# A change to a kernel

A Trainium2 kernel in raw Bass for eight cores. Each change is traced through the code before it is run; then its result is given, and at the end why.

## The inputs

From the reference program:

~~~python
kernel_name = 'mk_seq_postln_d1_jaxref_2048_223c92'
~~~

The reference program's inputs, by name, type and shape, before any split over the cores:

~~~text
L0_attn_x: float32 [4, 4096, 2048]
L0_attn_W_Q: float32 [2048, 1536]
L0_attn_W_K: float32 [2048, 1536]
L0_attn_W_V: float32 [2048, 1536]
L0_attn_W_O: float32 [1536, 2048]
L0_attn_FK0: float32 [1792, 32]
L0_attn_PK0: float32 [4, 8, 64]
L0_attn_FV0: float32 [1792, 32]
L0_attn_PV0: float32 [4, 8, 64]
L0_attn_FK1: float32 [1024, 64]
L0_attn_PK1: float32 [8, 8, 64]
L0_attn_FV1: float32 [1024, 64]
L0_attn_PV1: float32 [8, 8, 64]
L0_ffn_w_gate: float32 [2048, 8192]
L0_ffn_w_up: float32 [2048, 8192]
L0_ffn_w_down: float32 [8192, 2048]
~~~

## The kernel

This version passes the check below. Parts that the changes do not touch are left out, as marked.

~~~python
import numpy as np
import ml_dtypes
from collections import deque
from contextlib import ExitStack
import concourse.bass as bass
import concourse.mybir as mybir
from concourse.bass_utils import run_bass_kernel_spmd
F32 = mybir.dt.float32
BF16 = mybir.dt.bfloat16
U16 = mybir.dt.uint16
AF = mybir.ActivationFunctionType
ALU = mybir.AluOpType
D = 2048
T = 4096
NCK = 16
HPN = 12
FF = 8192
EPS = 1e-5
ORDER_A = (6, 7, 4, 5, 2, 3, 0, 1)
GA = []
for b_, L_ in enumerate(ORDER_A):
    if L_ % 2 == 0:
        GA += [(b_, "Q", i) for i in range(6)]
    GA += [(b_, "c", i) for i in range(2)] + [(b_, "K", i) for i in range(6)]
    GA += [(b_, "V", i) for i in range(8)]
NA = len(GA)
GA_OF = {g: n for n, g in enumerate(GA)}
UNITS = [(s, hp) for hp in range(6) for s in range(4)]
UNITS += [(s, hp) for hp in range(6, 12) for s in range(2)] + [(s, hp) for s in (2, 3) for hp in range(6, 12)]
UNIT_OF = {w: u for u, w in enumerate(UNITS)}
NU = len(UNITS)
FIRST = [0]
for s_, _ in UNITS:
    FIRST.append(FIRST[-1] + 8 * s_ + 5)
NSTEP = FIRST[-1]
STEP_UNIT = [u for u in range(NU) for _ in range(FIRST[u + 1] - FIRST[u])]
NTASK = 24
def task_of(u):
    return UNITS[u][1] if u < 36 else u - 24
def last_unit(a):
    return 4 * a + 3 if a < 6 else (2 * a + 13 if a < 12 else a + 24)
def pieces(n):
    s = UNITS[STEP_UNIT[n]][0]
    j = n - FIRST[STEP_UNIT[n]]
    if j < 8 * s:
        return ((j, 0, 512, 0),)
    own, oth = 8 * s, 8 * s + 4
    return (((own, 0, 512, 0),), ((oth, 0, 512, 0),),
            ((own + 1, 128, 384, 0), (own + 3, 384, 128, 384)),
            ((oth + 1, 128, 384, 0), (oth + 3, 384, 128, 384)),
            ((own + 2, 256, 256, 0), (oth + 2, 256, 256, 256)))[j - 8 * s]
def diagonal(n):
    d = n - FIRST[STEP_UNIT[n] + 1] + 5
    return d if d >= 0 else None
MASKED = []
for n_ in range(NSTEP):
    MASKED.append((MASKED[-1] if n_ else 0) + (diagonal(n_) is not None))
def wo_in(fm):
    return 2 if fm < 2 else (6 if fm < 8 else HPN)
WO_OFF = [0, 2048, 4096, 5888, 7680, 9472] + [11264 + 1024 * i for i in range(6)]
def wo_col(ho, fm):
    return WO_OFF[ho] + 128 * fm - (0 if ho < 2 else (256 if ho < 6 else 1024))
def n_atoms(item):
    return {"Q": 16, "K": 16, "V": 16, "wo": 0, "sum": 16, "ssq": 16}[item[0]] + (
        wo_in(item[2]) if item[0] == "wo" else 0)
LEAD = 100.0
def schedule(rate1=3.1, rate2=2.45, bonus=7.0):
    out, items = [], []
    base = deque()
    for tt in range(8):
        if tt % 2 == 0:
            base.extend(("Q", tt, i) for i in range(6))
        base.extend(("K", tt, i) for i in range(6))
        base.extend(("V", tt, i) for i in range(8))
    norms = deque()
    rows = deque()
    apps = deque()
    later = deque()
    resid = {}
    done = set()
    cur = [None, 0]
    now = [0]
    obq = deque(range(4))
    def emit(*w):
        out.append(w)
    def try_obload():
        while obq:
            s = obq[0]
            last = UNIT_OF[(s, 11)] if s < 3 else UNIT_OF[(3, 10)]
            if ("norm", last) not in done or ("V", 7, 7) not in done or (s == 3 and ("wo", 1, 15) not in done):
                return
            obq.popleft()
            emit("obload", s)
            later.append((now[0] + 24, s))
    def finished(it):
        done.add(it)
        kind = it[0]
        if it == ("Q", 6, 5):
            emit("woload", 0)
        if kind in "QKV" and it[2] == (7 if kind == "V" else 5):
            emit("store", kind, it[1])
        if it[:1] + it[2:] == ("V", 7):
            tt = it[1]
            if tt < 6:
                emit("xload", tt + 2)
            if tt == 6:
                emit("woload", 1)
            if tt == 7:
                emit("xres", 0)
                emit("xres", 1)
        if kind == "ssq":
            emit("rstd", it[1])
            if it[1] < 3:
                apps.append((now[0] + 2, "mr", it[1]))
                apps.extend((now[0] + 3 + 2 * fm, "app", it[1], fm) for fm in range(16))
            else:
                emit("mr", it[1])
        try_obload()
    def output(force=False):
        while later and (force or later[0][0] <= now[0]):
            s = later[0][1]
            if s >= 2 and (s not in resid or not (force or resid[s] + 24 <= now[0])):
                return
            later.popleft()
            base.extend(("wo", s, fm) for fm in range(16 if s < 3 else 8))
            if s < 3:
                base.extend((("sum", s), ("ssq", s)))
    def start():
        if base:
            cur[0] = base.popleft()
        else:
            return False
        cur[1] = 0
        items.append(cur[0])
        if cur[0][0] == "sum":
            for fm in range(4):
                emit("sq", cur[0][1], fm)
        return True
    def pump(q):
        while q > 0:
            if cur[0] is None and not start():
                return 0.0
            it = cur[0]
            emit("atom", len(items) - 1, cur[1])
            q -= 0.5 if it[0] == "V" and it[2] % 2 else 1.0
            if it[0] == "ssq" and cur[1] < 12:
                emit("sq", it[1], cur[1] + 4)
            cur[1] += 1
            if cur[1] == n_atoms(it):
                emit("evict", len(items) - 1)
                cur[0] = None
                finished(it)
        return q
    def until(what):
        while what not in done:
            pump(1.0)
    def late(force=False):
        while apps and (force or apps[0][0] <= now[0]):
            w = apps.popleft()
            emit(*w[1:])
            if w[1:] == ("app", 0, 15):
                emit("xres", 2)
                resid[2] = now[0]
            if w[1:] == ("app", 1, 15):
                emit("xres", 3)
                resid[3] = now[0]
            if w[1:] == ("app", 2, 15):
                emit("x1store", 2)
    def row(force=False):
        while rows and (force or rows[0][0] <= now[0]):
            u = rows.popleft()[1]
            emit("rows", u)
            emit("rstore", u)
            norms.append((now[0] + 10, u))
    def norm(force=False):
        while norms and (force or norms[0][0] <= now[0]):
            u = norms.popleft()[1]
            emit("norm", u)
            done.add(("norm", u))
            if u != NU - 1:
                emit("ostore", u)
            try_obload()
    def load(a):
        if a >= 6:
            until(("V", 2 * UNITS[last_unit(a)][0] + 1, 7))
        emit("load", a)
    def values(m):
        u = STEP_UNIT[m]
        if m == FIRST[u] and u > 0:
            pump(bonus)
        emit("av", m)
        if m == FIRST[u + 1] - 1:
            if u >= 3:
                while ("norm", u - 3) not in done:
                    row(True)
                    norm(True)
            emit("fo", u)
            rows.append((now[0] + 1, u))
            a = task_of(u)
            if last_unit(a) == u and a + 2 < NTASK:
                load(a + 2)
    load(0)
    load(1)
    pump(LEAD)
    credit = 0.0
    def mask(m):
        if diagonal(m) is not None:
            emit("mask", m)
    for n in range(0, NSTEP, 2):
        now[0] = n
        for m in (n, n + 1):
            emit("sc", m)
            emit("exp", m)
        if n:
            mask(n - 2)
            mask(n - 1)
        row()
        norm()
        late()
        output()
        rate = rate1 if ("V", 7, 7) not in done else rate2
        credit = pump(credit + 2 * rate)
        if n:
            values(n - 2)
            values(n - 1)
    late(True)
    mask(NSTEP - 2)
    mask(NSTEP - 1)
    values(NSTEP - 2)
    values(NSTEP - 1)
    while ("wo", 3, 7) not in done:
        now[0] += 1
        row()
        norm()
        output(True)
        pump(8.0)
        late(True)
    row(True)
    norm(True)
    base.extend(("wo", 3, fm) for fm in range(8, 16))
    base.extend((("sum", 3), ("ssq", 3)))
    until(("ssq", 3))
    return out, items
SCHED, ITEMS = schedule()
ITEM_OF = {it: i for i, it in enumerate(ITEMS)}
def build_program():
    nc = bass.Bass("TRN2", target_bir_lowering=False)
    st = ExitStack()
    E = st.enter_context
    dt = nc.dram_tensor
    xb = dt("xb", [8, 4, 128, 2048], F32, kind="ExternalInput").ap()
    w1q = dt("w1q", [128, 4608], F32, kind="ExternalInput").ap()
    w1k = dt("w1k", [128, 4608], F32, kind="ExternalInput").ap()
    w1v = dt("w1v", [128, 4608], F32, kind="ExternalInput").ap()
    w2q = dt("w2q", [6, 128, 2048], F32, kind="ExternalInput").ap()
    w2k = dt("w2k", [6, 128, 2048], F32, kind="ExternalInput").ap()
    w2v = dt("w2v", [6, 128, 2048], F32, kind="ExternalInput").ap()
    wf = dt("wf", [128, 1920], F32, kind="ExternalInput").ap()
    pb0 = dt("pb0", [64, 256], F32, kind="ExternalInput").ap()
    pb1 = dt("pb1", [128, 512], F32, kind="ExternalInput").ap()
    wo = dt("wo", [17, 128, 1024], F32, kind="ExternalInput").ap()
    wg = dt("wg", [64, 128, NCK * 128], F32, kind="ExternalInput").ap()
    wu = dt("wu", [64, 128, NCK * 128], F32, kind="ExternalInput").ap()
    wd = dt("wd", [16, 4, 128, 2048], F32, kind="ExternalInput").ap()
    msk = dt("msk", [128, 1536], BF16, kind="ExternalInput").ap()
    eyes = dt("eyes", [128, 256], BF16, kind="ExternalInput").ap()
    outT = dt("outT", [D, 2048], F32, kind="ExternalOutput").ap()
    kspill = dt("kspill", [HPN, 128, T], BF16, kind="Internal").ap()
    vspill = dt("vspill", [HPN, 128, 32 * 130], BF16, kind="Internal").ap()
    qspill = dt("qspill", [HPN, 128, 2048], BF16, kind="Internal").ap()
    ospill = dt("ospill", [4, HPN, 128, 512], BF16, kind="Internal").ap()
    rspill = dt("rspill", [NU, 1024], BF16, kind="Internal").ap()
    x1spill = dt("x1spill", [128, 16384], BF16, kind="Internal").ap()
    NCOL = 106208
    ar = E(nc.sbuf_tensor("ar", [128, NCOL], BF16))
    def A(off, cols, r0=0, rows=128):
        return ar[r0:r0 + rows, off:off + cols]
    w2v_o, w2k_o, w2q_o = 0, 12288, 24576
    xblk_o, st_o, ST = 36864, 53248, 10304
    psk_o, psv_o, psq_o = 73856, 80000, 86240
    e_o, fo_o, osp_o, sm_o, bc_o, msk_o = 89312, 94432, 97504, 99552, 101600, 104672
    w1q_o, w1k_o, w1v_o = st_o, st_o + 4608, st_o + 9216
    wf_o, pb0_o, pb1_o, cb_o = st_o + 13824, st_o + 15744, st_o + 16000, st_o + 16512
    wo_o, mom_o, sq_o, tmp1_o = 24576, 41984, 86240, 88288
    PSQ = (psq_o, e_o)
    OB = (0, 73856, 80000, 73856)
    XR = (45056, 16384)
    RC = 16384
    REG = (0, 16384, 32768, 63488, 79872)
    wring_o, NW = 53248, 5
    ab_o, s_o, mn_o = 49152, 96256, 98304
    sm32 = A(sm_o, 2048, rows=1).bitcast(F32)
    mean1 = E(nc.sbuf_tensor("mean1", [128, 128], BF16))
    eye = A(msk_o, 256)
    ps = E(nc.psum_tensor("ps", [128, 4096], F32))
    def bank(b, rows=128, cols=512, coff=0, r0=0):
        return ps[r0:r0 + rows, 512 * b + coff: 512 * b + coff + cols]
    def banks(b, n):
        return ps[:, b * 512:(b + n) * 512]
    S = lambda n: E(nc.semaphore(n))
    d_wq0, d_wq1, d_wf, d_wk, d_wv = S("d_wq0"), S("d_wq1"), S("d_wf"), S("d_wk"), S("d_wv")
    d_eye, d_wt2, d_mk, d_wo = S("d_eye"), [S("d_wt2%d" % i) for i in range(3)], S("d_mk"), S("d_wo")
    d_xp = [S("d_xp%d" % i) for i in range(3)]
    d_xb = [S("d_xb0"), S("d_xb1")]
    d_ks, d_vs, d_qs = [S("d_ks0"), S("d_ks1")], [S("d_vs0"), S("d_vs1")], [S("d_qs0"), S("d_qs1")]
    d_st = [S("d_st0"), S("d_st1")]
    d_os = [S("d_os%d" % i) for i in range(4)]
    d_rs, d_rl = [S("d_rs0"), S("d_rs1")], [S("d_rl%d" % i) for i in range(3)]
    d_ob, d_xr = [S("d_ob%d" % i) for i in range(4)], [S("d_xr0"), S("d_xr1")]
    d_w = [S("d_w%d" % i) for i in range(NW)]
    d_x1s = S("d_x1s")
    d_x1 = [S("d_x1%d" % i) for i in range(4)]
    d_so = [S("d_so0"), S("d_so1")]
    d_sl = [S("d_sl%d" % i) for i in range(4)]
    s_init, s_pg, s_ev = S("s_init"), S("s_pg"), S("s_ev")
    s_sc, s_exp, s_msk, s_av = S("s_sc"), S("s_exp"), S("s_msk"), S("s_av")
    s_fo, s_ln, s_rec, s_nm = S("s_fo"), S("s_ln"), S("s_rec"), S("s_nm")
    s_sq, s_ssq, s_mm, s_rs, s_t1, s_app = S("s_sq"), S("s_ssq"), S("s_mm"), S("s_rs"), S("s_t1"), S("s_app")
    s_dv, s_pc, s_si, s_h, s_hs = S("s_dv"), S("s_pc"), S("s_si"), S("s_h"), S("s_hs")
    s_r2, s_q2, s_st2, s_mom, s_ml = S("s_r2"), S("s_q2"), S("s_st2"), S("s_mom"), S("s_ml")
    s_t2, s_ap2, s_hl, s_xm = S("s_t2"), S("s_ap2"), S("s_hl"), S("s_xm")
    def f32(off, n):
        return A(off, 2 * n).bitcast(F32)
    def xblk(par):
        return A(xblk_o + par * 8192, 8192)
    def eslot(n):
        return A(e_o + (n % 5) * 1024, 1024)
    def fo(u):
        return A(fo_o + (u % 3) * 1024, 1024, rows=65)
    def rowb(u):
        return A(sm_o + (u % 2) * 1024, 1024, r0=32, rows=1)
    def bcast(u):
        return A(bc_o + (u % 3) * 1024, 1024, rows=64)
    def kslot(a, kt, hd):
        return A(st_o + (a % 2) * ST + kt * 128, 128, r0=64 * hd, rows=64)
    def vslot(a, kt, hd):
        return A(st_o + (a % 2) * ST + 4096 + kt * 130 + 65 * hd, 65)
    def qslot(u, hd):
        a = task_of(u)
        return A(st_o + (a % 2) * ST + 8256 + (512 * UNITS[u][0] if a < 12 else 0), 512, r0=64 * hd, rows=64)
    def psv(slot):
        return A(psv_o + slot * 3120, 3120)
    def c_buf(b, i):
        return A(cb_o + (b % 2) * 1024 + 512 * i, 512, rows=64 if i == 0 else 128)
    def xres(s, fm):
        return A(XR[s % 2] + fm * 512, 512)
    def sqs(s, fm):
        return A(sq_o + (fm % 4) * 512, 512)
    def ev_item(it):
        return NA + ITEM_OF[it] + 1
    def o_count(k, upto):
        return sum(1 for u in range(upto + 1) if u % 4 == k)
    def w1(base, i, kc):
        return A(base + kc * 256 + i * 128, 128) if i < 2 else A(base + 512 + kc * 512 + (i - 2) * 128, 128)
    def pe_first(t):
        for n, (b, kind, i) in enumerate(GA):
            L = ORDER_A[b]
            x_ = xblk(b % 2)
            g = bank(n % 8)
            def xc(kc, c0=0, w=512):
                return x_[:, kc * 512 + c0: kc * 512 + c0 + w]
            if b > 0 and (n == 0 or GA[n - 1][0] != b):
                t.wait_ge(d_xb[b % 2], 16 * ((b + 1) // 2 if b % 2 else b // 2))
            if n >= 8:
                t.wait_ge(s_ev, n - 7)
            if kind == "Q":
                if b == 0 and i == 0:
                    t.wait_ge(d_xp[0], 16)
                    t.wait_ge(d_wq0, 16)
                if b == 0 and i == 2:
                    t.wait_ge(d_xp[1], 32)
                    t.wait_ge(d_wq1, 16)
                nk = 2 if i < 2 else 8
                for kc in range(nk):
                    mm = t.matmul(g, w1(w1q_o, i, kc), xc(kc), start=(kc == 0), stop=(kc == nk - 1))
            elif kind == "c":
                if b == 0 and i == 0:
                    t.wait_ge(d_xp[2], 16)
                    t.wait_ge(d_wf, 48)
                lo, w, off = ((2, 64, wf_o), (8, 128, wf_o + 14 * 64))[i]
                for kc in range(lo, 16):
                    mm = t.matmul(bank(n % 8, rows=w), A(off + (kc - lo) * w, w), xc(kc),
                                  start=(kc == lo), stop=(kc == 15))
            elif kind == "K":
                if b == 0 and i == 0:
                    t.wait_ge(d_wk, 16)
                nk = 2 if i < 2 else 8
                for kc in range(nk - 1):
                    t.matmul(g, w1(w1k_o, i, kc), xc(kc), start=(kc == 0), stop=False)
                if i < 2:
                    t.wait_ge(s_ev, GA_OF[(b, "c", 0)] + 1)
                    t.matmul(g, A(pb0_o + i * 128, 128, rows=32), c_buf(b, 0)[0:32, :], start=False, stop=False)
                else:
                    t.wait_ge(s_ev, GA_OF[(b, "c", 1)] + 1)
                    t.matmul(g, A(pb1_o + (i - 2) * 128, 128, rows=64), c_buf(b, 1)[0:64, :],
                             start=False, stop=False)
                mm = t.matmul(g, w1(w1k_o, i, nk - 1), xc(nk - 1), start=False, stop=True)
            else:
                if b == 0 and i == 0:
                    t.wait_ge(d_wv, 16)
                ts, half = divmod(i, 2)
                nk, w = (2, 256) if half == 0 else (8, 512)
                off = w1v_o + 512 * half
                g = bank(n % 8, cols=w)
                for kc in range(nk - 1):
                    t.matmul(g, xc(kc, ts * 128, 128), A(off + kc * w, w), start=(kc == 0), stop=False)
                if half == 0:
                    t.matmul(g, c_buf(b, 0)[32:64, ts * 128:(ts + 1) * 128], A(pb0_o, 256, r0=32, rows=32),
                             start=False, stop=False, tile_position=(32, 0))
                else:
                    t.matmul(g, c_buf(b, 1)[64:128, ts * 128:(ts + 1) * 128], A(pb1_o, 512, r0=64, rows=64),
                             start=False, stop=False, tile_position=(64, 0))
                mm = t.matmul(g, xc(nk - 1, ts * 128, 128), A(off + (nk - 1) * w, w), start=False, stop=True)
            mm.then_inc(s_pg, 1)
    def values_out(slot, ts, h0, nh):
        return psv(slot).rearrange("p (h t j x) -> p h t j x", h=6, t=4, j=2)[:, h0:h0 + nh, ts, :, 0:64]
    def values_in(b, nh):
        return bank(b, cols=128 * nh).rearrange("p (h j x) -> p h j x", h=nh, j=2)
    def dve_first(v):
# ... lines 420 to 422 left out
        for n, (b, kind, i) in enumerate(GA):
# ... lines 424 to 428 left out
            elif kind == "c":
                ev = v.tensor_copy(c_buf(b, i), bank(n % 8, rows=64 if i == 0 else 128))
            elif kind == "K":
                if i == 0 and b >= 2:
# ... lines 433 to 440 left out
    def store_k(sy, slot, L, h0):
        sy.dma_start(out=kspill[h0:h0 + 6, :, L * 512:(L + 1) * 512].rearrange("h p x -> p h x"),
                     in_=A(psk_o + slot * 3072, 3072).rearrange("p (h x) -> p h x", h=6)).then_inc(d_ks[slot], 16)
    def store_v(sy, slot, L, h0):
        sy.dma_start(out=vspill[h0:h0 + 6, :, L * 520:(L + 1) * 520].rearrange("h p x -> p h x"),
                     in_=psv(slot).rearrange("p (h x) -> p h x", h=6)).then_inc(d_vs[slot], 16)
    def store_q(sy, slot, s, h0):
        sy.dma_start(out=qspill[h0:h0 + 6, :, s * 512:(s + 1) * 512].rearrange("h p x -> p h x"),
                     in_=A(PSQ[slot], 3072).rearrange("p (h x) -> p h x", h=6)).then_inc(d_qs[slot], 16)
    def sp_first(sy):
        sy.dma_start(out=A(msk_o, 1536), in_=msk).then_inc(d_mk, 16)
        for b, L in enumerate(ORDER_A):
            if L % 2 == 0:
                sy.wait_ge(s_ev, GA_OF[(b, "Q", 5)] + 1)
                store_q(sy, b // 2 % 2, L // 2, 0)
            sy.wait_ge(s_ev, GA_OF[(b, "K", 5)] + 1)
            store_k(sy, b % 2, L, 0)
            sy.wait_ge(s_ev, GA_OF[(b, "V", 7)] + 1)
            store_v(sy, b % 2, L, 0)
    def pool_first(p):
        def xpart(L, par, g0, g1):
            return p.dma_start(out=xblk(par)[:, g0 * 2048:g1 * 2048].rearrange("p (g n) -> p g n", g=g1 - g0),
                               in_=xb[L, g0:g1].rearrange("g p n -> p g n"))
# ... lines 464 to 469 left out
        p.dma_start(out=A(wf_o, 1920), in_=wf).then_inc(d_wf, 16)
        p.dma_start(out=A(pb0_o, 256, rows=64), in_=pb0).then_inc(d_wf, 16)
        p.dma_start(out=A(pb1_o, 512), in_=pb1).then_inc(d_wf, 16)
        p.dma_start(out=A(w1k_o, 4608), in_=w1k).then_inc(d_wk, 16)
# ... lines 474 to 482 left out
    def pe_attention(t):
        t.wait_ge(s_ev, NA)
        for what, *k in SCHED:
            if what == "sc":
                pe_scores(t, k[0])
            elif what == "av":
                pe_values(t, k[0])
            elif what == "atom":
                pe_atom(t, k[0], k[1])
    def pe_scores(t, n):
# ... lines 493 to 498 left out
        ps_ = pieces(n)
        for pi, (kt, q0, w, c0) in enumerate(ps_):
            for hd in range(2):
                mm = t.matmul(bank(2 * (n % 2) + hd, cols=w, coff=c0), kslot(a, kt, hd),
                              qslot(u, hd)[:, q0:q0 + w], start=True, stop=True, tile_position=(64 * hd, 0))
        mm.then_inc(s_sc, 1)
    def pe_values(t, n):
# ... lines 506 to 511 left out
        ps_ = pieces(n)
        for hd in range(2):
            for pi, (kt, q0, w, c0) in enumerate(ps_):
                mm = t.matmul(bank(6 + hd, rows=65, cols=w, coff=q0), vslot(task_of(u), kt, hd),
                              eslot(n)[:, hd * 512 + c0: hd * 512 + c0 + w], start=(n == FIRST[u]),
                              stop=(n == FIRST[u + 1] - 1 and pi == len(ps_) - 1))
        mm.then_inc(s_av, 1)
    def pe_atom(t, gi, j):
        it = ITEMS[gi]
# ... lines 521 to 560 left out
    def act_attention(a):
        a.wait_ge(d_qs[1], 32)
        for what, *k in SCHED:
            if what == "exp":
# ... lines 565 to 568 left out
                a.activation(eslot(n), banks(2 * (n % 2), 2), AF.Exp, scale=0.125).then_inc(s_exp, 1)
            elif what == "rows":
                u = k[0]
                a.wait_ge(s_fo, u + 1)
                if u > 0:
                    a.wait_ge(s_rec, u)
                a.activation(sm32, A(fo_o + (u % 3) * 1024, 1024, r0=64, rows=1), AF.Ln).then_inc(s_ln, 1)
                a.wait_ge(s_ln, u + 1)
                if u >= 2:
# ... lines 578 to 616 left out
    def dve_norm(v, u):
        if u == NU - 1:
            o = OB[3] + 11 * 512
        else:
            o = osp_o + (u % 4) * 512
            if u >= 4:
                v.wait_ge(d_os[u % 4], 16 * (u // 4))
        v.wait_ge(d_rl[u % 3], 16 * (u // 3 + 1))
        v.tensor_tensor(A(o, 512, rows=64), fo(u)[0:64, 0:512], bcast(u)[:, 0:512], ALU.mult)
        v.tensor_tensor(A(o, 512, r0=64, rows=64), fo(u)[0:64, 512:1024], bcast(u)[:, 512:1024],
                        ALU.mult).then_inc(s_nm, 1)
    def dve_mask(v, n):
        d = diagonal(n)
        kind = (0, 1, 0, 1, 2)[d]
        es = eslot(n).rearrange("p (h c x) -> p h c x", h=2, c=4)
        mk = A(msk_o + kind * 512, 512).rearrange("p (h c x) -> p h c x", h=2, c=2)
        v.wait_ge(s_exp, n + 1)
        if d < 2:
            es, mk = es[:, :, 0, :], mk[:, :, 0, :]
        elif d < 4:
            es = es[:, :, 0:4:3, :]
        else:
            es = es[:, :, 0:4:2, :]
        v.tensor_tensor(es, es, mk, ALU.mult).then_inc(s_msk, 1)
    def dve_evict(v, gi):
        it = ITEMS[gi]
        kind, b = it[0], 4 + gi % 2
        v.wait_ge(s_pg, NA + gi + 1)
        if kind == "Q":
            if it[2] == 0:
                v.wait_ge(d_qs[0], 16 * (2 + it[1] // 2))
            ev = v.tensor_copy(A(psq_o + it[2] * 512, 512), bank(b))
        elif kind == "K":
            if it[2] == 0:
                v.wait_ge(d_ks[it[1] % 2], 16 * (4 + it[1] // 2))
            ev = v.tensor_copy(A(psk_o + (it[1] % 2) * 3072 + it[2] * 512, 512), bank(b))
        elif kind == "V":
            if it[2] == 0:
                v.wait_ge(d_vs[it[1] % 2], 16 * (4 + it[1] // 2))
            h0, nh = (0, 4) if it[2] % 2 == 0 else (4, 2)
            ev = v.tensor_copy(values_out(it[1] % 2, it[2] // 2, h0, nh), values_in(b, nh))
        elif kind == "wo":
            _, s, fm = it
            if fm == 0:
                v.wait_ge(d_xr[s % 2], 16 * (s // 2 + 1))
            ev = v.tensor_tensor(xres(s, fm), bank(b), xres(s, fm), ALU.add)
        elif kind == "sum":
            s = it[1]
            if s > 0:
                v.wait_ge(s_app, 16 * s)
            v.tensor_copy(f32(mom_o, 512), bank(b)).then_inc(s_ev, 1)
            v.wait_ge(s_ev, ev_item(it))
            v.tensor_tensor(f32(mom_o + 1024, 512), f32(mom_o, 512), f32(mom_o, 512), ALU.mult).then_inc(s_mm, 1)
            return
        else:
            v.wait_ge(s_mm, 2 * it[1] + 1)
            ev = v.scalar_tensor_tensor(f32(mom_o + 1024, 512), bank(b), EPS, f32(mom_o + 1024, 512),
                                        ALU.add, ALU.subtract)
        ev.then_inc(s_ev, 1)
    def dve_app(v, s, fm):
        n = 16 * s + fm
        tmp = f32(tmp1_o, 512)
        if fm == 0:
            v.wait_ge(s_mm, 2 * s + 2)
        if n > 0:
            v.wait_ge(s_app, n)
        v.tensor_tensor(tmp, xres(s, fm), f32(mom_o + 2048, 512), ALU.mult).then_inc(s_t1, 1)
        v.wait_ge(s_t1, n + 1)
        dst = A(REG[0] + fm * 1024 + s * 512, 512) if s < 2 else xres(s, fm)
        v.tensor_tensor(dst, tmp, f32(mom_o, 512), ALU.subtract).then_inc(s_app, 1)
    def store_x1(sy, s):
        sy.wait_ge(s_app, 16 * (s + 1))
        sy.dma_start(out=x1spill.rearrange("p (f t) -> p f t", f=16)[:, :, (s - 2) * 512:(s - 1) * 512],
                     in_=A(XR[s % 2], 8192).rearrange("p (f t) -> p f t", f=16)).then_inc(d_x1s, 16)
    def sp_attention(sy):
        for what, *k in SCHED:
            if what == "store":
                kind, tt = k
                sy.wait_ge(s_ev, ev_item((kind, tt, 7 if kind == "V" else 5)))
                if kind == "Q":
                    store_q(sy, 0, tt // 2, 6)
                elif kind == "K":
                    store_k(sy, tt % 2, tt, 6)
                else:
                    store_v(sy, tt % 2, tt, 6)
            elif what == "load":
                sp_load(sy, k[0])
            elif what == "ostore":
                u = k[0]
                sy.wait_ge(s_nm, u + 1)
                sy.dma_start(out=ospill[UNITS[u][0], UNITS[u][1]], in_=A(osp_o + (u % 4) * 512, 512)
                             ).then_inc(d_os[u % 4], 16)
            elif what == "rstore":
                sp_rows(sy, k[0])
            elif what == "obload":
                sp_obload(sy, k[0])
            elif what == "x1store":
                store_x1(sy, k[0])
    def sp_rows(sy, u):
        sy.wait_ge(s_rec, u + 1)
        sy.dma_start(out=rspill[u:u + 1, :], in_=rowb(u)).then_inc(d_rs[u % 2], 16)
        sy.wait_ge(d_rs[u % 2], 16 * (u // 2 + 1))
        if u >= 3:
            sy.wait_ge(s_nm, u - 2)
        sy.dma_start(out=bcast(u), in_=rspill[u].partition_broadcast(64)).then_inc(d_rl[u % 3], 16)
    def sp_load(sy, a):
        o = st_o + (a % 2) * ST
        if a < 2:
            sy.wait_ge(s_pg, NA)
        else:
            sy.wait_ge(s_av, FIRST[last_unit(a - 2) + 1])
        if a < 6:
            hp, nt, q0, nq = a, 32, 0, 2048
            stores = 4
        else:
            s, hp = UNITS[last_unit(a)]
            nt, q0, nq = 8 * s + 8, 512 * s if s > 1 else 0, 512 if s > 1 else 1024
            stores = 4 + s + 1
        if a % 6 == 0:
            for par in range(2):
                sy.wait_ge(d_ks[par], 16 * stores)
                sy.wait_ge(d_vs[par], 16 * stores)
            sy.wait_ge(d_qs[0], 16 * (stores - 2))
            sy.wait_ge(d_qs[1], 32)
        sy.dma_start(out=A(o, nt * 128), in_=kspill[hp, :, 0:nt * 128]).then_inc(d_st[a % 2], 16)
        sy.dma_start(out=A(o + 8256, nq), in_=qspill[hp, :, q0:q0 + nq]).then_inc(d_st[a % 2], 16)
        sy.dma_start(out=A(o + 4096, nt * 130), in_=vspill[hp, :, 0:nt * 130]).then_inc(d_st[a % 2], 16)
    def sp_obload(sy, s):
        nh = 12 if s < 3 else 11
        last = UNIT_OF[(s, nh - 1)]
        for i in range(4):
            sy.wait_ge(d_os[i], 16 * o_count(i, last))
        if s == 0:
            sy.wait_ge(s_pg, ev_item(("V", 7, 7)))
        elif s == 1:
            for par in range(2):
                sy.wait_ge(d_ks[par], 16 * 8)
        elif s == 2:
            for par in range(2):
                sy.wait_ge(d_vs[par], 16 * 8)
        else:
            sy.wait_ge(s_pg, ev_item(("wo", 1, 15)))
        sy.dma_start(out=A(OB[s], 512 * nh).rearrange("p (h q) -> p h q", h=nh),
                     in_=ospill[s, 0:nh].rearrange("h p q -> p h q")).then_inc(d_ob[s], 16)
    def pool_attention(p):
        for what, *k in SCHED:
            if what == "xload":
                tt = k[0]
                p.wait_ge(s_pg, ev_item(("V", tt - 2, 7)))
                p.dma_start(out=xblk(tt % 2).rearrange("p (g n) -> p g n", g=4),
                            in_=xb[tt].rearrange("g p n -> p g n")).then_inc(d_xb[tt % 2], 16)
            elif what == "woload":
                g0, g1 = ((0, 11), (11, 17))[k[0]]
                p.wait_ge(s_pg, ev_item((("Q", 6, 5), ("V", 6, 7))[k[0]]))
                p.dma_start(out=A(wo_o + 1024 * g0, 1024 * (g1 - g0)).rearrange("p (g n) -> p g n", g=g1 - g0),
                            in_=wo[g0:g1].rearrange("g p n -> p g n")).then_inc(d_wo, 16)
            elif what == "xres":
                s = k[0]
                if s < 2:
                    p.wait_ge(s_pg, ev_item(("V", 7, 7)))
                else:
                    p.wait_ge(s_app, 16 * (s - 1))
                p.dma_start(out=A(XR[s % 2], 8192).rearrange("p (g n) -> p g n", g=4),
                            in_=xb[2 * s].rearrange("g p n -> p g n")).then_inc(d_xr[s % 2], 16)
        p.wait_ge(s_av, FIRST[last_unit(NTASK - 2) + 1])
    def x1f(blk, fm):
        return A(REG[blk] + fm * 1024, 1024)
    def hslot(blk, k):
        region = ((2, 3, 4, 1), (2, 3, 4, 0))[blk][k // 16]
        return A(REG[region] + (k % 16) * 1024, 1024)
    def wslot(p_):
        return A(wring_o + (p_ % NW) * 2048, 2048)
    def sqb(fm):
        return A(ab_o + (fm % 2) * 1024, 1024)
    def quarters(blk, fm):
        return (3, 0, 1, 2) if blk == 0 and fm == 15 else (0, 1, 2, 3)
    def moments(blk):
        base = REG[4] if blk == 0 else s_o
        return [f32(base + 2048 * i, 1024) for i in range(3)]
    def ostage(blk, fm):
        base = REG[4] + 6144 if blk == 0 else ab_o
        return f32(base + 2048 * (fm % 2), 1024)
    def pe_ffn(t):
        for blk in range(2):
# ... lines 801 to 850 left out
    def pe_stats(t, blk, fm):
        t.wait_ge(s_q2, 16 * blk + fm + 1)
        sq = sqb(fm)
        for i, src in enumerate((x1f(blk, fm), sq)):
            for th in range(2):
                mm = t.matmul(bank(4 + 2 * i + th), mean1[:, :], src[:, th * 512:(th + 1) * 512],
                              start=(fm == 0), stop=(fm == 15))
        mm.then_inc(s_st2, 1)
    def act_ffn(a):
        for blk in range(2):
            for k in range(64):
                K, p = 64 * blk + k, 192 * blk + 2 * k
                a.wait_ge(s_pc, p + 1)
                if K >= 2:
                    a.wait_ge(s_h, K - 1)
                a.activation(A(s_o + (k % 2) * 1024, 1024), banks(4 * (k % 2), 2),
                             AF.Silu).then_inc(s_si, 1)
                if blk == 1 and k == 0:
                    act_moments(a, 0)
        act_moments_last(a)
    def act_moments(a, blk):
        m_, v_, r_ = moments(blk)
        a.wait_ge(s_mom, 4 * blk + 3)
        a.activation(r_, v_, AF.Ln).then_inc(s_ml, 1)
        a.wait_ge(s_ml, 2 * blk + 1)
        a.activation(r_, r_, AF.Exp, scale=-0.5).then_inc(s_ml, 1)
    def dve_moments(v, blk):
        m_, v_, r_ = moments(blk)
        v.wait_ge(s_st2, 16 * (blk + 1))
        v.tensor_copy(m_, banks(4, 2)).then_inc(s_mom, 1)
        v.wait_ge(s_mom, 4 * blk + 1)
        v.tensor_tensor(v_, m_, m_, ALU.mult).then_inc(s_mom, 1)
        v.wait_ge(s_mom, 4 * blk + 2)
        v.scalar_tensor_tensor(v_, banks(6, 2), EPS, v_, ALU.add, ALU.subtract).then_inc(s_mom, 1)
        v.wait_ge(s_ml, 2 * blk + 2)
        v.tensor_tensor(m_, m_, r_, ALU.mult).then_inc(s_mom, 1)
        v.wait_ge(s_mom, 4 * blk + 4)
    def olast(fm):
        return f32(REG[4] + 2048 * (fm % 4), 1024)
    def mean_part(i):
        return A(REG[3] + 1024 * i, 1024)
    LASTB = (0, 2, 6, 4)
    def pe_last(t):
        for fm in range(16):
            b = LASTB[fm % 4]
            if fm == 0:
                t.wait_ge(d_eye, 16)
                t.wait_ge(s_hl, 2)
            if fm == 2:
                t.wait_ge(s_mom, 5)
            if fm >= 4:
                t.wait_ge(s_ap2, 16 + fm - 3)
            for th in range(2):
                cols = slice(th * 512, (th + 1) * 512)
                t.matmul(bank(b + th), eye[:, 0:128], x1f(1, fm)[:, cols], start=True, stop=False)
                t.matmul(bank(b + th), eye[:, 128:256], mean_part(0)[:, cols], start=False, stop=False)
                mm = t.matmul(bank(b + th), eye[:, 128:256], mean_part(1)[:, cols], start=False, stop=True)
            mm.then_inc(s_xm, 1)
    def act_moments_last(a):
        m_, v_, r_ = moments(1)
        a.wait_ge(s_st2, 32)
        a.activation(v_, banks(4, 2), AF.Square).then_inc(s_ml, 1)
        a.wait_ge(s_mom, 5)
        a.activation(r_, v_, AF.Ln).then_inc(s_ml, 1)
        a.wait_ge(s_ml, 4)
        a.activation(r_, r_, AF.Exp, scale=-0.5).then_inc(s_ml, 1)
    def dve_last(v):
        m_, v_, r_ = moments(1)
        v.wait_ge(s_ml, 3)
        v.scalar_tensor_tensor(v_, banks(6, 2), EPS, v_, ALU.add, ALU.subtract).then_inc(s_mom, 1)
        v.tensor_copy(mean_part(0), banks(4, 2)).then_inc(s_hl, 1)
        v.wait_ge(s_hl, 1)
        v.tensor_tensor(mean_part(1), banks(4, 2), mean_part(0), ALU.subtract).then_inc(s_hl, 1)
        v.wait_ge(s_ml, 5)
        for fm in range(16):
            if fm >= 4:
                v.wait_ge(d_sl[fm % 4], 16 * (fm // 4))
            v.wait_ge(s_xm, fm + 1)
            v.tensor_tensor(olast(fm), banks(LASTB[fm % 4], 2), r_, ALU.mult).then_inc(s_ap2, 1)
    def dve_apply(v, blk, fm):
        m_, v_, r_ = moments(blk)
        n = 16 * blk + fm
        xf, o = x1f(blk, fm), ostage(blk, fm)
        if n >= 2:
            v.wait_ge(d_so[fm % 2], 16 * (n // 2))
        v.tensor_tensor(o, xf, r_, ALU.mult).then_inc(s_t2, 1)
        v.wait_ge(s_t2, n + 1)
        v.tensor_tensor(o, o, m_, ALU.subtract).then_inc(s_ap2, 1)
    def dve_ffn(v, dv):
        for blk in range(2):
            for k in range(64):
                K, p = 64 * blk + k, 192 * blk + 2 * k
                i = k % 4
                if blk == 1 and k == 0:
                    dve_sums(v, 0, 15)
                if blk == 0 and k < 3:
                    for fm in range(*((0, 8), (8, 12), (12, 16))[k]):
                        dve_app(v, 3, fm)
                if blk == 0 and k == 3:
                    v.wait_ge(s_app, 64)
                    v.wait_ge(d_x1s, 16)
                v.wait_ge(s_si, K + 1)
                v.wait_ge(s_pc, p + 2)
                if blk == 1 and k == 32:
                    v.wait_ge(d_so[0], 128)
                    v.wait_ge(d_so[1], 128)
                if k == 48:
                    v.wait_ge(s_ap2, 16) if blk == 1 else v.wait_ge(d_x1s, 32)
                v.tensor_tensor(hslot(blk, k), banks(4 * (k % 2) + 2, 2), A(s_o + (k % 2) * 1024, 1024),
                                ALU.mult).then_inc(s_h, 1)
                if blk == 1 and k == 0:
                    dve_moments(v, 0)
                if blk == 1 and 2 <= k < 18:
                    dve_apply(v, 0, k - 2)
                if i < 3:
                    continue
                h = [hslot(blk, k - 3 + j) for j in range(4)]
                ab = [A(ab_o + j * 1024, 1024) for j in range(4)]
                m1, m2, n1, n2 = (A(mn_o + j * 1024, 1024) for j in range(4))
                v.wait_ge(s_h, K + 1)
                if K >= 4:
                    v.wait_ge(s_hs, K // 4)
                for j in range(4):
                    v.tensor_scalar(ab[j].bitcast(U16), h[j].bitcast(U16), 0x7fff, None, ALU.bitwise_and).then_inc(s_dv, 1)
                    dv += 1
                v.wait_ge(s_dv, dv)
                for o, x, y, op in ((m1, ab[0], ab[1], ALU.max), (m2, ab[2], ab[3], ALU.max),
                                    (n1, ab[0], ab[1], ALU.min), (n2, ab[2], ab[3], ALU.min)):
                    v.tensor_tensor(o, x, y, op).then_inc(s_dv, 1)
                    dv += 1
                v.wait_ge(s_dv, dv - 2)
                v.tensor_tensor(m1, m1, m2, ALU.min).then_inc(s_dv, 1)
                v.wait_ge(s_dv, dv)
                v.tensor_tensor(n1, n1, n2, ALU.max).then_inc(s_dv, 1)
                dv += 2
                v.wait_ge(s_dv, dv)
                v.tensor_tensor(m1, m1, n1, ALU.max).then_inc(s_dv, 1)
                dv += 1
                v.wait_ge(s_dv, dv)
                for j in range(4):
                    v.tensor_tensor(ab[j], ab[j], m1, ALU.is_ge).then_inc(s_dv, 1)
                    dv += 1
                for j in range(4):
                    v.wait_ge(s_dv, dv - 3 + j)
                    mul = v.tensor_tensor(h[j], ab[j], h[j], ALU.mult)
                mul.then_inc(s_hs, 1)
            for fm in range(16):
                v.wait_ge(s_pc, 192 * blk + 128 + 4 * (fm + 1))
                v.tensor_tensor(x1f(blk, fm), banks(2 * (fm % 2), 2), x1f(blk, fm), ALU.add).then_inc(s_r2, 1)
                if blk == 1 or fm < 15:
                    dve_sums(v, blk, fm)
        dve_last(v)
    def dve_sums(v, blk, fm):
        n = 16 * blk + fm
        v.wait_ge(s_r2, n + 1)
        if n >= 2:
            v.wait_ge(s_st2, n - 1)
        if fm == 0:
            v.wait_ge(s_hs, 16 * (blk + 1))
        v.tensor_tensor(sqb(fm), x1f(blk, fm), x1f(blk, fm), ALU.mult).then_inc(s_q2, 1)
    def sp_ffn(sy):
        store_x1(sy, 3)
        sy.dma_start(out=eye, in_=eyes).then_inc(d_eye, 16)
        sy.wait_ge(d_x1s, 32)
        sy.wait_ge(s_pc, 192 - 3)
        for i in range(4):
            sy.dma_start(out=A(REG[1] + i * 4096, 4096), in_=x1spill[:, i * 4096:(i + 1) * 4096]).then_inc(d_x1[i], 16)
        for fm in range(16):
            sy.wait_ge(s_ap2, fm + 1)
            sy.dma_start(out=outT[fm * 128:(fm + 1) * 128, 0:1024], in_=ostage(0, fm)).then_inc(d_so[fm % 2], 16)
        for fm in range(16):
            sy.wait_ge(s_ap2, 16 + fm + 1)
            sy.dma_start(out=outT[fm * 128:(fm + 1) * 128, 1024:2048], in_=olast(fm)).then_inc(d_sl[fm % 4], 16)
        for i in range(2):
            sy.wait_ge(d_so[i], 16 * 8)
        for i in range(4):
            sy.wait_ge(d_sl[i], 16 * 4)
    def pool_ffn(g):
        for blk in range(2):
            for j in range(192):
                p = 192 * blk + j
                if j < 128:
                    src = (wg, wu)[j % 2][j // 2]
                else:
                    fm, q = divmod(j - 128, 4)
                    src = wd[fm, quarters(blk, fm)[q]]
                if p >= NW:
                    g.wait_ge(s_pc, p - NW + 1)
                g.dma_start(out=wslot(p), in_=src).then_inc(d_w[p % NW], 16)
    with nc.Block() as block:
        @block.tensor
        def _(t):
            pe_first(t)
            pe_attention(t)
            pe_ffn(t)
        @block.vector
        def _(v):
            dve_first(v)
            dve_attention(v)
            dve_ffn(v, 0)
        @block.scalar
        def _(a):
            act_attention(a)
            act_ffn(a)
        @block.sync
        def _(sy):
            sp_first(sy)
            sp_attention(sy)
            sp_ffn(sy)
        @block.gpsimd
        def _(p):
            pool_first(p)
            pool_attention(p)
            pool_ffn(p)
    return nc, st
_PERM = None
def _perm():
    global _PERM
    if _PERM is None:
        p = np.arange(FF)
        _PERM = 4 * (p % 2048) + (p // 2048)
    return _PERM
def _wtiles(w):
    r = w.reshape(NCK, 128, 64, 128).transpose(2, 1, 0, 3).reshape(64, 128, NCK * 128)
    return np.ascontiguousarray(r[_fill()])
def _fill():
    k = np.arange(64)
    return k // 4 + 16 * (k % 4)
def _wdown(w):
    r = w.reshape(64, 128, 16, 128)[_fill()].reshape(4, 16, 128, 16, 128)
    return np.ascontiguousarray(r.transpose(3, 0, 2, 1, 4).reshape(16, 4, 128, 2048))
def _blockdiag(P):
    nh, r, dk = P.shape
    out = np.zeros((nh * r, nh * dk), np.float32)
    for h in range(nh):
        out[h * r:(h + 1) * r, h * dk:(h + 1) * dk] = P[h]
    return out
def _masks(parity):
    tri = (np.arange(128)[:, None] <= np.arange(128)[None, :]).astype(np.float32)
    oth = np.full((128, 128), float(parity), np.float32)
    out = np.zeros((128, 3, 2, 2, 128), np.float32)
    for kind, (m0, m1) in enumerate(((tri, tri), (oth, oth), (tri, oth))):
        out[:, kind, :, 0] = m0[:, None]
        out[:, kind, :, 1] = m1[:, None]
    return out.reshape(128, 1536).astype(ml_dtypes.bfloat16)
def _chunks(w):
    c = w.shape[0] // 128
    return w.reshape(c, 128, -1).transpose(1, 0, 2).reshape(128, -1)
def _tier01(w):
    return np.ascontiguousarray(np.concatenate([_chunks(w[:256, :256]), _chunks(w[:1024, 256:768])], 1))
def _pieces(w, n):
    return np.ascontiguousarray(w.reshape(128, -1, n).transpose(1, 0, 2))
def _tier2(w):
    return _pieces(_chunks(w[:, 768:]), 2048)
def _tiles(parity):
    out = []
    for g in range(4):
        own = [2 * (4 * g + i) + parity for i in range(4)]
        out += own + [2 * (4 * g + i) + 1 - parity for i in range(4)]
    return out
_CACHE = {}
# ... lines 1112 to 1143 left out
def kernel(**inputs):
    in_maps = prep_inputs(**inputs)
    if "nc" not in _CACHE:
        nc, st = build_program()
        _CACHE["nc"] = nc
        _CACHE["st"] = st
    res = run_bass_kernel_spmd(_CACHE["nc"], in_maps, core_ids=list(range(8)))
    return assemble(res.results)
def assemble(results):
    out = np.empty((4, 32, 128, D), np.float32)
    for c in range(8):
        o = np.asarray(results[c]["outT"])
        out[c // 2, c % 2::2] = o.T.reshape(16, 128, D)
    return out.reshape(4, T, D)
~~~

## The check

Each version is built for the chip and then run in the instruction-level simulator with its race detector on. The run must end, and the outputs must be finite and agree with the reference within bounds. A version can fail by a data race, a semaphore race, a deadlock, NaN or inf, wrong values, a read of memory that it has not written, or a refusal by the build. The simulator fills memory that was never written with NaN and refuses most reads of bytes that still belong to an earlier tile. The race detector takes semaphore waits and drains, with what follows from them, as order. Queue order serves between TensorE's matmuls and transposes, except in the row-tile case below; on another engine it does not order a compute instruction's write after an earlier compute instruction's read, whatever the distance. It also counts as data races, when nothing orders them, two engines on one PSUM bank and 32-partition quadrant, reads included; two matmuls from different row tiles of one tiling mode into one bank and quadrant; and two Pool instructions in which different Q7 cores both read or both write the same 16 partitions, the cores being counted from each operand's start partition. A wait on an engine's compute instruction covers its earlier compute instructions. Most reads of SBUF or PSUM bytes last written under another tensor's name are refused, padding included.

## Change 1, to the kernel above

~~~diff
--- before.py
+++ after.py
@@ -26,7 +26,7 @@
 NA = len(GA)
 GA_OF = {g: n for n, g in enumerate(GA)}
 UNITS = [(s, hp) for hp in range(6) for s in range(4)]
-UNITS += [(s, hp) for hp in range(6, 12) for s in range(2)] + [(s, hp) for s in (2, 3) for hp in range(6, 12)]
+UNITS += [(s, hp) for s0 in (0, 2) for hp in range(6, 12) for s in (s0, s0 + 1)]
 UNIT_OF = {w: u for u, w in enumerate(UNITS)}
 NU = len(UNITS)
 FIRST = [0]
@@ -34,11 +34,11 @@
     FIRST.append(FIRST[-1] + 8 * s_ + 5)
 NSTEP = FIRST[-1]
 STEP_UNIT = [u for u in range(NU) for _ in range(FIRST[u + 1] - FIRST[u])]
-NTASK = 24
+NTASK = 18
 def task_of(u):
-    return UNITS[u][1] if u < 36 else u - 24
+    return UNITS[u][1] if u < 24 else 6 + (u - 24) // 2
 def last_unit(a):
-    return 4 * a + 3 if a < 6 else (2 * a + 13 if a < 12 else a + 24)
+    return 4 * a + 3 if a < 6 else 2 * a + 13
 def pieces(n):
     s = UNITS[STEP_UNIT[n]][0]
     j = n - FIRST[STEP_UNIT[n]]
@@ -64,7 +64,7 @@
     return {"Q": 16, "K": 16, "V": 16, "wo": 0, "sum": 16, "ssq": 16}[item[0]] + (
         wo_in(item[2]) if item[0] == "wo" else 0)
 LEAD = 100.0
-def schedule(rate1=3.1, rate2=2.45, bonus=7.0):
+def schedule(rate1=3.7, rate2=1.7, bonus=7.0):
     out, items = [], []
     base = deque()
     for tt in range(8):
@@ -223,20 +223,20 @@
         if n:
             values(n - 2)
             values(n - 1)
-    late(True)
     mask(NSTEP - 2)
     mask(NSTEP - 1)
     values(NSTEP - 2)
     values(NSTEP - 1)
     while ("wo", 3, 7) not in done:
-        now[0] += 1
+        now[0] += 3
         row()
         norm()
+        late()
         output(True)
-        pump(8.0)
-        late(True)
+        pump(16.0)
     row(True)
     norm(True)
+    late(True)
     base.extend(("wo", 3, fm) for fm in range(8, 16))
     base.extend((("sum", 3), ("ssq", 3)))
     until(("ssq", 3))
@@ -308,7 +308,7 @@
     d_rs, d_rl = [S("d_rs0"), S("d_rs1")], [S("d_rl%d" % i) for i in range(3)]
     d_ob, d_xr = [S("d_ob%d" % i) for i in range(4)], [S("d_xr0"), S("d_xr1")]
     d_w = [S("d_w%d" % i) for i in range(NW)]
-    d_x1s = S("d_x1s")
+    d_x1s = [S("d_x1s0"), S("d_x1s1")]
     d_x1 = [S("d_x1%d" % i) for i in range(4)]
     d_so = [S("d_so0"), S("d_so1")]
     d_sl = [S("d_sl%d" % i) for i in range(4)]
@@ -337,7 +337,7 @@
         return A(st_o + (a % 2) * ST + 4096 + kt * 130 + 65 * hd, 65)
     def qslot(u, hd):
         a = task_of(u)
-        return A(st_o + (a % 2) * ST + 8256 + (512 * UNITS[u][0] if a < 12 else 0), 512, r0=64 * hd, rows=64)
+        return A(st_o + (a % 2) * ST + 8256 + (512 * UNITS[u][0] if a < 12 else 512 * (UNITS[u][0] - 2)), 512, r0=64 * hd, rows=64)
     def psv(slot):
         return A(psv_o + slot * 3120, 3120)
     def c_buf(b, i):
@@ -687,7 +687,7 @@
     def store_x1(sy, s):
         sy.wait_ge(s_app, 16 * (s + 1))
         sy.dma_start(out=x1spill.rearrange("p (f t) -> p f t", f=16)[:, :, (s - 2) * 512:(s - 1) * 512],
-                     in_=A(XR[s % 2], 8192).rearrange("p (f t) -> p f t", f=16)).then_inc(d_x1s, 16)
+                     in_=A(XR[s % 2], 8192).rearrange("p (f t) -> p f t", f=16)).then_inc(d_x1s[s - 2], 16)
     def sp_attention(sy):
         for what, *k in SCHED:
             if what == "store":
@@ -730,7 +730,7 @@
             stores = 4
         else:
             s, hp = UNITS[last_unit(a)]
-            nt, q0, nq = 8 * s + 8, 512 * s if s > 1 else 0, 512 if s > 1 else 1024
+            nt, q0, nq = 8 * s + 8, 512 * (s - 1), 1024
             stores = 4 + s + 1
         if a % 6 == 0:
             for par in range(2):
@@ -948,14 +948,14 @@
                         dve_app(v, 3, fm)
                 if blk == 0 and k == 3:
                     v.wait_ge(s_app, 64)
-                    v.wait_ge(d_x1s, 16)
+                    v.wait_ge(d_x1s[0], 16)
                 v.wait_ge(s_si, K + 1)
                 v.wait_ge(s_pc, p + 2)
                 if blk == 1 and k == 32:
                     v.wait_ge(d_so[0], 128)
                     v.wait_ge(d_so[1], 128)
                 if k == 48:
-                    v.wait_ge(s_ap2, 16) if blk == 1 else v.wait_ge(d_x1s, 32)
+                    v.wait_ge(s_ap2, 16) if blk == 1 else v.wait_ge(d_x1s[1], 16)
                 v.tensor_tensor(hslot(blk, k), banks(4 * (k % 2) + 2, 2), A(s_o + (k % 2) * 1024, 1024),
                                 ALU.mult).then_inc(s_h, 1)
                 if blk == 1 and k == 0:
@@ -1011,7 +1011,8 @@
     def sp_ffn(sy):
         store_x1(sy, 3)
         sy.dma_start(out=eye, in_=eyes).then_inc(d_eye, 16)
-        sy.wait_ge(d_x1s, 32)
+        sy.wait_ge(d_x1s[0], 16)
+        sy.wait_ge(d_x1s[1], 16)
         sy.wait_ge(s_pc, 192 - 3)
         for i in range(4):
             sy.dma_start(out=A(REG[1] + i * 4096, 4096), in_=x1spill[:, i * 4096:(i + 1) * 4096]).then_inc(d_x1[i], 16)
~~~

### Trace

1. Hunks in order.
 - `UNITS`: tail becomes pairs (0,hp),(1,hp) and then (2,hp),(3,hp).
 - `NTASK`, `task_of`, `last_unit`: 18 tasks; touches the staging slots, `d_st`, `load`.
 - `rate1` 3.7, `rate2` 1.7: pump rates, so emission order.
 - End of `schedule`: `late(True)` leaves the head and the loop body; `late()` each pass, `now` +3, pump 16, one `late(True)` after.
 - `d_x1s` becomes two semaphores: `store_x1`, `dve_ffn`, `sp_ffn`.
 - `qslot`: column offset for a ≥ 12. `sp_load`: q0, nq.

2. Unit numbering. Units 0..23 are unchanged, 24..35 are (0,6),(1,6)..(1,11), and 36..47 are (2,6),(3,6)..(2,11),(3,11). NU stays 48. Steps are 68·6 + 18·6 + 50·6 = 816, even. `task_of(24)`=6, `task_of(36)`=12, `task_of(47)`=17. `last_unit` gives 6→25, 11→35, 12→37, 17→47. `FIRST` and `MASKED` are rebuilt from the new list.

3. Loads. a=6: UNITS[25]=(1,6), so nt=16, q0=0, nq=1024, stores=6. a=12: UNITS[37]=(3,6), so nt=32, q0=1024, nq=1024, stores=8. Columns end at 8256+1024=9280, under ST=10304; V fills 4096..8256. `qslot` for s=2,3 gives offsets 0 and 512, matching q0=1024. Unit (2,hp) uses kt up to 23 of the 32 loaded.
 Is stores=8 reachable? Each parity of K and V has 4 first-phase and 4 second-phase stores: 8. `d_qs[0]` has 2+4=6, equal to stores−2. `load(12)` runs `until(("V", 7, 7))` first, so every store is ahead of it on the SP queue. The old a=18 load carried the same counts.

4. Staging slot reuse. `sy.wait_ge(s_av, FIRST[last_unit(a - 2) + 1])`: a=14 waits for unit 37, a=17 for unit 43 (task 15). The load for a+2 is emitted after the av it waits for, and before task a+2's scores, since task a+1's two units lie between. The consumer's `d_st` wait lies in lines left out of `pe_scores`. Pool's last wait is `last_unit(16)`=45; the weight ring 53248..63488 lies inside slot 0 (ending at 63552), which task 16, the last even task, frees at unit 45. Task 17 sits in slot 1.

5. Does the faster rate let store semaphores mix? With `rate1` 3.7 more stores may stand ahead of load 6. `v.wait_ge(d_ks[it[1] % 2], 16 * (4 + it[1] // 2))` makes each eviction into a psk half wait for the preceding store of that parity, so two stores on one semaphore are never in flight together. V and Q evictions carry the same kind of wait.

6. The order of the output loads' last units has changed: unit (3,10) is now 45 and (2,11) is 46. `obq` keeps s=2 first. Unit 46 ends at m=786, its fo comes at n=788, its row at 790, its norm at 800; then `ostore 46`, `obload 2`, and `obload 3` follow at once if wo 1 is finished.
 For s=2, upto=46: waits of 12,12,12,11 stores. For s=3, upto=45: 12,12,11,11. Can `d_os[2]` ≥ 176 be met by store 46 while store 42 is unfinished? `dve_norm(46)` waits `d_os[2]` ≥ 16·11 before writing, so 42 landed before 46 began; and SP already passed 192 for obload 2.

7. Is wo 1 finished by then? The Q/K/V cost totals 1920 atoms. After LEAD 100, about 4.1 per step with bonuses ends them near step 443. Unit 34 ends near 503, so wo 0 enters base near 540, and wo 1 about 12 steps later. Each wo set is 2·2+6·6+8·12=136, plus 32 for sum and ssq. At about 2 per step wo 0 with its statistics ends near 624, wo 1 near 692, ssq 1 near 708. Hence `obload 3` at 800 follows, and its `s_pg` wait names an earlier atom.

8. DVE self-waits. `v.wait_ge(s_app, 16 * s)` in the sum eviction needs all earlier apps emitted first, or DVE waits on itself.
 - sum 1: app 0 runs about 627..657, while sum 1 starts near 692.
 - sum 2: app 1 runs about 711..743; wo 2 cannot start until after 816 (`later` is due at 824).
 - sum 3: the final `late(True)` precedes the base extension with sum 3.
 `resid[2]` and `resid[3]` are set near 657 and 743, so `output(True)` does not stall. Base stays empty from about 708 until the main loop ends; `pump` returns 0, harmlessly.

9. Final loop by hand. First pass now=817: row 47 is emitted (due 815). Then 820, 823, 826, 829: norm 47 (due 827). `output(True)` on the first pass appends wo 2, sum 2, ssq 2 and wo 3 fm 0..7: 136+32+40=208 atoms, 13 passes of 16. ssq 2 ends in pass 11 (847); mr 2 is due 849, apps from 850. Pass 12 (850) emits mr and app 0; pass 13 adds app 1; `late(True)` emits the rest and `x1store 2`. App 2 works in XR[0], the wo 3 evictions in XR[1], so they do not meet. wo 3 fm<8 uses 6 heads at most; fm≥8, needing unit 47, comes after norm 47.

10. Norm 47 writes `OB[3] + 11 * 512`, columns 79488..80000, also OB[1]'s head 11. `dve_norm` has no wait on wo 1 there, so is the overwrite ordered after PE's reads? The DVE queue passed `v.wait_ge(s_pg, NA + gi + 1)` for ("wo",1,15) near step 692, before norm 47. It is disjoint from obload 3's 73856..79488.

11. Later reuse by the FFN. `mn_o` 98304..102400 covers the osp slot of unit 46 (98528..99040). Formerly `obload 3` waited through 46; now obload 3 only asks through 45. Obload 2 asks through 46 with `d_os[2]` ≥ 192, on the same SP queue and before obload 3's issue, so anything waiting for obload 3 follows store 46. The consuming `d_ob` wait is in `pe_atom`, left out. `s_o` covers osp slots 0 and part of 1 (units 44, 45), fo slot 2 (unit 47) and the end of fo slot 1 (unit 46); all are behind those waits and the norm 47 increment, as NU is unchanged.

12. `d_x1s`. `store_x1` indexes s−2: s=2→0, s=3→1. k==3 protects XR[0] with `[0]` ≥ 16, k==48 protects XR[1] with `[1]` ≥ 16, and SP waits for both before reading `x1spill`. Every printed use is converted, and the split removes a shared count. `pe_ffn` is left out partly; its printed neighbours load through `d_x1[i]`.

13. Weighing. Numbering, staging columns, store counts and the end-of-schedule order all agree. The riskiest new access is the FFN reuse of unit 46's osp bytes, now closed by obload 2's `sy.wait_ge(d_os[i], 16 * o_count(i, last))`; next is the self-wait on `s_app` for sum 3, closed by the `late(True)` after the loop. Hidden waits in `pe_scores` and `pe_atom` leave some residue. The forecast is a pass.

Verdict before the run: it passes the check (chance of passing: 87 in 100).

### Result

The version passed the check. It also gave the right result on a Trainium2 chip.

## Why change 1 passed

A near version failed with a semaphore race:

~~~text
SemaphoreRace: DVE (I-25564) waits for semaphore $144 d_x1s >= 16, which can be met by SP (I-30854) (incremented it to 16) and also by SP (I-30856) (incremented it to 32): on hardware the wait may pass after either.
~~~

From that version to this one:

~~~diff
--- before.py
+++ after.py
@@ -309,5 +309,5 @@
     d_ob, d_xr = [S("d_ob%d" % i) for i in range(4)], [S("d_xr0"), S("d_xr1")]
     d_w = [S("d_w%d" % i) for i in range(NW)]
-    d_x1s = S("d_x1s")
+    d_x1s = [S("d_x1s0"), S("d_x1s1")]
     d_x1 = [S("d_x1%d" % i) for i in range(4)]
     d_so = [S("d_so0"), S("d_so1")]
@@ -688,5 +688,5 @@
         sy.wait_ge(s_app, 16 * (s + 1))
         sy.dma_start(out=x1spill.rearrange("p (f t) -> p f t", f=16)[:, :, (s - 2) * 512:(s - 1) * 512],
-                     in_=A(XR[s % 2], 8192).rearrange("p (f t) -> p f t", f=16)).then_inc(d_x1s, 16)
+                     in_=A(XR[s % 2], 8192).rearrange("p (f t) -> p f t", f=16)).then_inc(d_x1s[s - 2], 16)
     def sp_attention(sy):
         for what, *k in SCHED:
@@ -949,5 +949,5 @@
                 if blk == 0 and k == 3:
                     v.wait_ge(s_app, 64)
-                    v.wait_ge(d_x1s, 16)
+                    v.wait_ge(d_x1s[0], 16)
                 v.wait_ge(s_si, K + 1)
                 v.wait_ge(s_pc, p + 2)
@@ -956,5 +956,5 @@
                     v.wait_ge(d_so[1], 128)
                 if k == 48:
-                    v.wait_ge(s_ap2, 16) if blk == 1 else v.wait_ge(d_x1s, 32)
+                    v.wait_ge(s_ap2, 16) if blk == 1 else v.wait_ge(d_x1s[1], 16)
                 v.tensor_tensor(hslot(blk, k), banks(4 * (k % 2) + 2, 2), A(s_o + (k % 2) * 1024, 1024),
                                 ALU.mult).then_inc(s_h, 1)
@@ -1012,5 +1012,6 @@
         store_x1(sy, 3)
         sy.dma_start(out=eye, in_=eyes).then_inc(d_eye, 16)
-        sy.wait_ge(d_x1s, 32)
+        sy.wait_ge(d_x1s[0], 16)
+        sy.wait_ge(d_x1s[1], 16)
         sy.wait_ge(s_pc, 192 - 3)
         for i in range(4):
~~~

The place most easily broken is the store of block 2 from `XR[0]` (columns 45056 to 53248). At k == 3 the Vector engine starts writing `ab_o` (49152), inside that range, so it must know that this store has finished.

In the near version both stores raise `d_x1s`, and the second is issued once `s_app` reaches 64. The Vector engine waits for that same 64 just before `v.wait_ge(d_x1s, 16)`, so both stores can be in flight. The message names this wait and both increments, I-30854 and I-30856. The rule is in the message; the skill's DMA page agrees, since two in-flight DMAs sharing a semaphore can fill a count before the first has landed.

`d_x1s[s - 2]` with `v.wait_ge(d_x1s[0], 16)` leaves one store that can meet the wait.

The starting kernel has the shared count too. Its protection was likely order: unit (2,11) ended much earlier there, so `x1store` 2 probably preceded the row DMAs of the last unit; the Vector engine waits on the broadcast's `d_rl` in norm 47, hence before the `s_app` count that `store_x1(sy, 3)` waits for. This would rest on the check taking a wait on a later DMA as covering an earlier one. That position is not run here. The new loop puts `x1store` 2 after them all, as the close ids suggest.

The trace in hindsight. Step 12 decided it: "the split removes a shared count" is the true reason, and its index map (s=2 to 0, s=3 to 1) recounts correctly. It gave this one clause and did not ask why the new schedule made a shared count unsafe; step 13 ranked the `osp` reuse above it.

Recounted: 816 steps, a Q/K/V pump cost of 1920 (odd V atoms count one half), 136 atoms per wo set, 208 atoms in 13 passes, unit 46 ending at 786, its norm at 800.

The pass settles, for the simulator, the `osp` reuse in step 11 and the hidden waits of `pe_scores` and `pe_atom` in steps 4 and 11. The step positions of step 7 were estimates.

To carry over. When a reordered schedule moves a DMA store next to a later store that raises the same semaphore, check each wait for the first count: if the second store's increment is ordered neither after that wait nor after the first store's increment, the wait may pass after either, and a semaphore of its own or an added wait ahead of the second store cures it.
